# A change to a kernel

A Trainium2 kernel in Tile for eight cores. Each change is traced through the code before it is run; then its result is given, and at the end why.

## The inputs

From the reference program:

~~~python
kernel_name = 'mk_prb_d1_jaxref_r8_0d6f52'
_drawn_inputs = setup_float32
def setup_float32(seed: int=0):
    np.random.seed(seed)
    _w = jnp.asarray
    def _L0_attn_setup():
        import jax, jax.numpy as jnp
        import numpy as np
        DIM_IN, DIM_K, DIM_V, N_QUERY = (128, 128, 128, 8)
        def _kaiming_uniform(key, shape):
            fan_in = shape[-2] if len(shape) > 1 else shape[-1]
            gain = 1.0 / np.sqrt(3.0)
            bound = gain * np.sqrt(3.0 / fan_in)
            return jax.random.uniform(key, shape, jnp.float32, -bound, bound)
        key = jax.random.key(0)
        kx, kq, kk, kv, ko = jax.random.split(key, 5)
        x = jax.random.normal(kx, (4, 256, DIM_IN), dtype=jnp.float32)
        proj_q = _kaiming_uniform(kq, (N_QUERY, DIM_IN, DIM_K))
        proj_k = _kaiming_uniform(kk, (DIM_IN, DIM_K))
        proj_v = _kaiming_uniform(kv, (DIM_IN, DIM_V))
        proj_o = _kaiming_uniform(ko, (N_QUERY, DIM_IN, DIM_V))
        return {'x': x, 'proj_q': proj_q, 'proj_k': proj_k, 'proj_v': proj_v, 'proj_o': proj_o}
    _L0_attn_in = _L0_attn_setup()
    def _L0_ffn_setup():
        import jax, jax.numpy as jnp
        import numpy as np
        A, M, H = (4, 128, 128)
        E, N = (8, 512)
        key = jax.random.key(0)
        kx, k1, k2 = jax.random.split(key, 3)
        x = jax.random.normal(kx, (A, M, H), dtype=jnp.float32)
        w1 = jax.random.normal(k1, (E, H, N), dtype=jnp.float32) * 0.02
        w2 = jax.random.normal(k2, (E, N, H), dtype=jnp.float32) * 0.02
        return {'x': x, 'w1': w1, 'w2': w2}
    _L0_ffn_in = _L0_ffn_setup()
    _d = {'L0_attn_x': _L0_attn_in['x'], 'L0_attn_proj_q': _L0_attn_in['proj_q'], 'L0_attn_proj_k': _L0_attn_in['proj_k'], 'L0_attn_proj_v': _L0_attn_in['proj_v'], 'L0_attn_proj_o': _L0_attn_in['proj_o'], 'L0_ffn_w1': _L0_ffn_in['w1'], 'L0_ffn_w2': _L0_ffn_in['w2']}
    _x0 = _d['L0_attn_x']
    _d['L0_attn_x'] = jax.random.normal(jax.random.fold_in(jax.random.key(0), 1), (8, 1024, 128), dtype=_x0.dtype)
    del _x0
    return _d
def setup_float32(seed=0):
    import zlib
    import numpy as np
    out = dict(_drawn_inputs(seed))
    spreads = {}
    factors = {}
    for name, (base, spread) in spreads.items():
        noise = np.random.default_rng([zlib.crc32(name.encode()), seed]).standard_normal(out[name].shape)
        drawn = base * np.exp(spread * noise) if base else spread * noise
        out[name] = jnp.asarray(drawn.astype(out[name].dtype))
    for name, factor in factors.items():
        out[name] = (out[name] * factor).astype(out[name].dtype)
    return out
def setup_inputs():
    return {k: jnp.asarray(v).astype(jnp.bfloat16) for k, v in setup_float32(0).items()}
~~~

## The kernel

This version passes the check below.

~~~python
from contextlib import ExitStack
import concourse.bass as bass
from concourse import mybir
from concourse.libnrt import PhysicalAddress, get_dma_mask_from_physical, logical_to_physical_core_id
from concourse.masks import make_identity
BF = mybir.dt.bfloat16
F32 = mybir.dt.float32
ACT = mybir.ActivationFunctionType
ALU = mybir.AluOpType
ET = mybir.EngineType
CORES = ("core_a", "core_b", "hbm")
NH = 8
NB = 8
CB = 2
NC = NB // CB
CQ = CB * 128
SHIFT = 50.0
LIMIT = 110.0 ** 2
AX = mybir.AxisListType.X
GROUP = [list(range(8))]
def input_shard_spec():
    return {
        "L0_attn_x": (CORES, None, None),
        "L0_ffn_w1": (CORES, None, None),
        "L0_ffn_w2": (CORES, None, None),
    }
def kernel(tc, ins, outs):
    nc = tc.nc
    x = ins["L0_attn_x"][0].rearrange("(p j) d -> p j d", j=NB)
    wq, wk = ins["L0_attn_proj_q"], ins["L0_attn_proj_k"]
    wv, wo = ins["L0_attn_proj_v"], ins["L0_attn_proj_o"]
    w1, w2 = ins["L0_ffn_w1"][0], ins["L0_ffn_w2"][0]
    out = outs[0][:, :, :].rearrange("r (p j) d -> p r (j d)", j=NB)
    with ExitStack() as ctx:
        const = ctx.enter_context(tc.sbuf_pool(name="const", bufs=1))
        ptp = ctx.enter_context(tc.sbuf_pool(name="ptp", bufs=4))
        small = ctx.enter_context(tc.sbuf_pool(name="small", bufs=4))
        ring = ctx.enter_context(tc.psum_pool(name="ring", bufs=3))
        accp = ctx.enter_context(tc.psum_pool(name="accp", bufs=2))
        def ctile(shape, dt, name):
            return const.tile(shape, dt, name=name)
        xt = ctile([128, NB, 128], BF, "xt")
        wk_t = ctile([128, 128], BF, "wk_t")
        wv_t = ctile([128, 128], BF, "wv_t")
        wo_t = ctile([128, 4, 2, 128], BF, "wo_t")
        wq_t = ctile([128, NH, 128], BF, "wq_t")
        w1_t = ctile([128, 512], BF, "w1_t")
        w2_t = ctile([128, 4, 128], BF, "w2_t")
        wor = wo[:, :, :].rearrange("(a two) d v -> a (two d) v", two=2).rearrange("a (p e) v -> p a e v", e=2)
        wqr = wq[:, :, :].rearrange("h d k -> d h k")
        nc.sync.dma_start(out=xt[:, 0:4], in_=x[:, 0:4])
        nc.scalar.dma_start(out=xt[:, 4:8], in_=x[:, 4:8])
        nc.sync.dma_start(out=wo_t[:], in_=wor)
        nc.scalar.dma_start(out=wv_t[:], in_=wv[:, :])
        nc.scalar.preload_act_table_set("natural_log_exp_and_others")
        nc.sync.dma_start(out=wk_t[:], in_=wk[:, :])
        nc.sync.dma_start(out=wq_t[:, 0:4], in_=wqr[:, 0:4])
        nc.sync.dma_start(out=wq_t[:, 4:8], in_=wqr[:, 4:8])
        nc.sync.dma_start(out=w1_t[:], in_=w1[:, :])
        nc.sync.dma_start(out=w2_t[:], in_=w2[:, :].rearrange("(c n) h -> n c h", n=128))
        warm = ctile([128, 512], BF, "warm")
        nc.vector.memset(warm[:], 0.0)
        eps_t = ctile([128, 1], F32, "eps_t")
        nc.vector.memset(eps_t[:], 1e-5)
        ident = ctile([128, 128], BF, "ident")
        make_identity(nc, ident[:])
        va = ctile([128, NB, NH, 130], BF, "va")
        nc.gpsimd.memset(va[:, :, :, 128:129], 1.0)
        ones = ctile([128, 1], BF, "ones")
        nc.vector.memset(ones[:], 1.0)
        mean_w = ctile([128, 1], BF, "mean_w")
        nc.vector.memset(mean_w[:], 1.0 / 512)
        xn = ctile([128, NB, 128], BF, "xn")
        xnT = ctile([128, NB, 128], BF, "xnT")
        xnTf = xnT[:].rearrange("p j t -> p (j t)")
        kT = ctile([128, NB, 128], BF, "kT")
        qT = ctile([128, NH, 1024], BF, "qT")
        sq = ctile([128, NH, 1024], BF, "sq")
        sqk = ctile([128, 1024], BF, "sqk")
        safe = ctile([128, 4], F32, "safe")
        good = ctile([128, 1], mybir.dt.int32, "good")
        xbar = ctile([128, 1], BF, "xbar")
        nkbar = ctile([128, 1], F32, "nkbar")
        yacc = ctile([128, NB, 128], F32, "yacc")
        yout = ctile([128, NB, 128], BF, "yout")
        every = ctile([128, NC, 8, CQ], BF, "every")
        woT = ctile([128, 1152], BF, "woT")
        bw = ctile([128, NH, 128], BF, "bw")
        ge = ctile([128, 128], BF, "ge")
        gall = ctile([128, 8, 128], BF, "gall")
        g_t = ctile([128, 128], BF, "g_t")
        def slot(dt=F32):
            return ring.tile([128, 1024], dt, name="slot", tag="slot")
        def flat(ap):
            return ap.rearrange("p a b -> p (a b)")
        cc = ctx.enter_context(tc.collective(replica_groups=GROUP, shared_outs=[gall[:], every[:]], sems=1 + NC))
        ctx.enter_context(tc.manual_schedule(engines={ET.PE, ET.Activation, ET.DVE, ET.SP}))
        st = ctile([128, NB, 6], F32, "st")
        mv = ctile([128, NB, 2], F32, "mv")
        lnv = ctile([128, NB], F32, "lnv")
        rstd = ctile([128, NB], F32, "rstd")
        def stats(js):
            for j in js:
                nc.vector.bn_stats(st[:, j], xt[:, j])
        def aggr(js):
            for j in js:
                nc.vector.bn_aggr(mv[:, j], st[:, j])
            sl = slice(js[0], js[-1] + 1)
            nc.scalar.activation(lnv[:, sl], mv[:, sl, 1], ACT.Ln, bias=eps_t[:])
            nc.scalar.activation(rstd[:, sl], lnv[:, sl], ACT.Exp, scale=-0.5)
        def apply(js):
            for j in js:
                nc.vector.tensor_scalar(xn[:, j], xt[:, j], mv[:, j, 0:1], rstd[:, j:j + 1],
                                        ALU.subtract, ALU.mult)
        def transposes(u):
            xps[u] = slot(BF)
            for i in range(4):
                nc.tensor.transpose(xps[u][:, i * 128:(i + 1) * 128], xn[:, 4 * u + i], ident[:])
        def evac_transposes(u):
            nc.vector.tensor_copy(xnTf[:, u * 512:(u + 1) * 512], xps[u][:, 0:512])
        xps = {}
        def evac_to(eng, dst, src):
            if eng == "a":
                nc.scalar.copy(dst, src)
            else:
                nc.vector.tensor_copy(dst, src)
        def wo_transposes(u):
            ps = slot(BF)
            if u == 0:
                nc.tensor.transpose(ps[:, 0:128], wv_t[:], ident[:])
            for i in range(4):
                nc.tensor.transpose(ps[:, 128 + i * 128:256 + i * 128], wo_t[:, 2 * u + i // 2, i % 2], ident[:])
            if u == 0:
                nc.scalar.copy(woT[:, 0:640], ps[:, 0:640])
            else:
                nc.vector.tensor_copy(woT[:, 640:1152], ps[:, 128:640])
        def bw_half(u):
            ps = slot()
            rhs = woT[:, 128 + u * 512:640 + u * 512].rearrange("v (a e p) -> v a p e", a=2, e=2)
            nc.tensor.matmul(ps[:, 0:512], woT[:, 0:128], rhs, start=True, stop=True)
            evac_to("v" if u else "a", flat(bw[:, 4 * u:4 * u + 4]), ps[:, 0:512])
        ps = slot()
        for i in range(7):
            nc.tensor.matmul(ps[:, 0:512], warm[:, 0:128], warm[:], start=True, stop=True)
        stats(range(0, 4))
        aggr(range(0, 4))
        stats(range(4, 8))
        wo_transposes(0)
        apply(range(0, 4))
        transposes(0)
        bw_half(0)
        aggr(range(4, 8))
        evac_transposes(0)
        kps = accp.tile([128, 512], F32, name="acc", tag="acc")
        for j in range(4):
            nc.tensor.matmul(kps[:, 0:1], xn[:, j], mean_w[:], start=(j == 0), stop=(j == 3))
        nc.vector.tensor_copy(xbar[:], kps[:, 0:1])
        nc.tensor.matmul(kps[:, 1:2], wk_t[:], xbar[:], start=True, stop=True)
        nc.vector.tensor_scalar(nkbar[:], kps[:, 1:2], -1.0, None, ALU.mult)
        items = []
        def keys(u):
            ps = accp.tile([128, 512], F32, name="acc", tag="acc")
            nc.tensor.matmul(ps[:], wk_t[:], xnTf[:, u * 512:(u + 1) * 512], start=True, stop=True)
            nc.scalar.activation(flat(kT[:, 4 * u:4 * u + 4]), ps[:], ACT.Identity, bias=nkbar[:])
        def square(eng, dst, src):
            eng.tensor_tensor(dst, src, src, ALU.mult)
        def q_item(c, u, eng, sq_eng=None):
            def fill(ps):
                for i in range(4):
                    nc.tensor.matmul(ps[:, i * CQ:(i + 1) * CQ], wq_t[:, 4 * u + i], xnTf[:, c * CQ:(c + 1) * CQ],
                                     start=True, stop=True)
            def evac(ps):
                q = qT[:, 4 * u:4 * u + 4, c * CQ:(c + 1) * CQ]
                evac_to(eng, q, ps[:].rearrange("p (h q) -> p h q", h=4))
                if sq_eng:
                    square(sq_eng, sq[:, 4 * u:4 * u + 4, c * CQ:(c + 1) * CQ], q)
            items.append((fill, evac, None))
        def v_item(t, u, eng):
            def fill(ps):
                for i in range(2):
                    nc.tensor.matmul(ps[:, i * 512:(i + 1) * 512], xnT[:, 2 * t + i], flat(bw[:, 4 * u:4 * u + 4]),
                                     start=True, stop=True)
            def evac(ps):
                evac_to(eng, va[:, 2 * t:2 * t + 2, 4 * u:4 * u + 4, 0:128],
                        ps[:].rearrange("p (j h d) -> p j h d", j=2, h=4))
            items.append((fill, evac, None))
        def run(item):
            ps = slot()
            item[0](ps)
            item[1](ps)
        nm = ctile([128, 5], BF, "nm")
        nmax = ctile([128, 5], F32, "nmax")
        def norms(ps, col, blocks):
            n = len(blocks)
            for i, b in enumerate(blocks):
                nc.tensor.matmul(ps[:, i:i + 1], b, ones[:], start=True, stop=True)
            nc.vector.reduce_max(nm[:, col:col + 1], ps[:, 0:n], axis=AX)
        def decide(ps, cols):
            n = len(cols)
            for i, c in enumerate(cols):
                nc.tensor.matmul(ps[:, 128 + i * 128:256 + i * 128], nm[:, c:c + 1].to_broadcast([128, 128]), ident[:],
                                 start=True, stop=True)
            nc.vector.reduce_max(nmax[:, cols[0]:cols[-1] + 1],
                                 ps[:, 128:128 + n * 128].rearrange("p (k t) -> p k t", k=n), axis=AX)
            k = cols[-1] - 1
            nc.vector.tensor_scalar(safe[:, k:k + 1], nmax[:, k + 1:k + 2], nmax[:, 0:1], LIMIT, ALU.mult, ALU.is_le)
        def q_squares(h0, h1, c):
            return [sq[:, h, q * 128:(q + 1) * 128] for h in range(h0, h1) for q in range(c * CB, (c + 1) * CB)]
        def bound_items(k, blocks):
            items.append((lambda ps: norms(ps, k + 1, blocks), lambda ps: None, None))
            items.append((lambda ps: decide(ps, [k + 1]), lambda ps: None, None))
        accs = {}
        def s_item(h, c, s):
            state = {}
            def fill(ps):
                for i in range(4):
                    nc.tensor.matmul(ps[:, i * CQ:(i + 1) * CQ], kT[:, s * 4 + i], qT[:, h, c * CQ:(c + 1) * CQ],
                                     start=True, stop=True)
            def evac(ps):
                state["pt"] = pt = ptp.tile([128, 4, CQ], BF, name="pt", tag="pt")
                nc.scalar.activation(flat(pt[:]), ps[:], ACT.Exp, bias=-SHIFT, scale=safe[:, c + h // 4:c + h // 4 + 1] if c == 0 else (safe[:, 2:3] if c == 1 else 1.0))
            def post():
                pt = state["pt"]
                if s == 0:
                    accs[h, c] = accp.tile([128, 512], F32, name="acc", tag="acc")
                acc = accs[h, c]
                for i in range(4):
                    kb = s * 4 + i
                    for qb in range(CB):
                        nc.tensor.matmul(acc[:, qb * 129:(qb + 1) * 129], pt[:, i, qb * 128:(qb + 1) * 128],
                                         va[:, kb, h, 0:129], start=(kb == 0 and qb == 0),
                                         stop=(kb == NB - 1 and qb == CB - 1), skip_group_check=True)
                if s == 1:
                    finish(h, c)
            items.append((fill, evac, post))
        def ffn_fill(ps):
            for j in range(NB):
                nc.tensor.matmul(ps[:, j * 128:(j + 1) * 128], xnT[:, j], g_t[:], start=True, stop=True)
        def ffn_item():
            def evac(ps):
                nc.vector.tensor_tensor(flat(yacc[:, 0:CB]), ps[:, 0:CQ], flat(yacc[:, 0:CB]), ALU.add)
                nc.vector.tensor_tensor(flat(yacc[:, CB:NB]), ps[:, CQ:1024], flat(xt[:, CB:NB]), ALU.add)
            items.append((ffn_fill, evac, None))
        def slow_path():
            ps = slot()
            ffn_fill(ps)
            nc.vector.tensor_tensor(flat(yacc[:]), ps[:], flat(xt[:]), ALU.add)
            m = ctile([128, 1], F32, "slow_m")
            r = ctile([128, 1], F32, "slow_r")
            pb = ctile([128, NB, 128], BF, "slow_p")
            pT = ctile([128, NB, 128], BF, "slow_pT")
            vh = ctile([128, NB, 130], BF, "slow_v")
            qh = ctile([128, 1024], BF, "slow_q")
            with tc.For_i(0, NH) as h:
                nc.vector.tensor_copy(vh[:], va[:, :, bass.ds(h, 1), :].rearrange("p k o d -> p k (o d)"))
                nc.vector.tensor_copy(qh[:], qT[:, bass.ds(h, 1), :].rearrange("p o q -> p (o q)"))
                for b in range(NB):
                    ps = slot()
                    for u in range(2):
                        nc.tensor.matmul(ps[:, u * 512:(u + 1) * 512], qh[:, b * 128:(b + 1) * 128],
                                         flat(kT[:, 4 * u:4 * u + 4]), start=True, stop=True)
                    nc.vector.reduce_max(m[:], ps[:], axis=AX, negate=True)
                    nc.scalar.activation(flat(pb[:]), ps[:], ACT.Exp, bias=m[:])
                    pp = slot(BF)
                    for kb in range(NB):
                        nc.tensor.transpose(pp[:, kb * 128:(kb + 1) * 128], pb[:, kb], ident[:])
                    nc.vector.tensor_copy(flat(pT[:]), pp[:])
                    acc = accp.tile([128, 512], F32, name="acc", tag="acc")
                    for kb in range(NB):
                        nc.tensor.matmul(acc[:, 0:129], pT[:, kb], vh[:, kb, 0:129],
                                         start=(kb == 0), stop=(kb == NB - 1))
                    nc.vector.reciprocal(r[:], acc[:, 128:129])
                    nc.vector.scalar_tensor_tensor(yacc[:, b], acc[:, 0:128], r[:], yacc[:, b], ALU.mult, ALU.add)
            nc.vector.tensor_copy(yout[:, 0:CB], yacc[:, 0:CB])
            nc.vector.memset(kT[:], 0.0)
            nc.vector.memset(va[:, :, :, 0:128], 0.0)
        def finish(h, c):
            acc = accs.pop((h, c))
            rl = small.tile([128, CB], F32, name="rl", tag="rl")
            a = acc[:, 0:CB * 129].rearrange("p (j d) -> p j d", j=CB)
            nc.vector.reciprocal(rl[:], a[:, :, 128])
            for i in range(CB):
                b = c * CB + i
                prev = xt[:, b] if c == 0 and h == 0 else yacc[:, b]
                nc.vector.scalar_tensor_tensor(yout[:, b] if h == NH - 1 else yacc[:, b],
                                               a[:, i, 0:128], rl[:, i:i + 1], prev, ALU.mult, ALU.add)
            if h == NH - 1 and c > 0:
                if c == 1:
                    gather(0)
                gather(c)
        def ffn_weights():
            w1T = ctile([128, 4, 128], BF, "w1T")
            ps = slot(BF)
            for c in range(4):
                nc.tensor.transpose(ps[:, c * 128:(c + 1) * 128], w1_t[:, c * 128:(c + 1) * 128], ident[:])
            nc.vector.tensor_copy(flat(w1T[:]), ps[:, 0:512])
            def second():
                ps = slot()
                for c in range(4):
                    nc.tensor.matmul(ps[:, 0:128], w1T[:, c], w2_t[:, c], start=(c == 0), stop=(c == 3))
                nc.vector.tensor_copy(ge[:], ps[:, 0:128])
                inc = cc.remote_dma_broadcast_einops(gall[:], ge[:], remote_sem=cc.sems[0], repeat="R p f -> S p R f")
                cc.wait_inc(cc.sems[0], inc, acquire=[gall[:]])
            def third():
                gs = ctile([128, 4, 128], F32, "gs")
                nc.vector.tensor_tensor(gs[:], gall[:, 0:4], gall[:, 4:8], ALU.add)
                nc.vector.tensor_tensor(gs[:, 0:2], gs[:, 0:2], gs[:, 2:4], ALU.add)
                nc.vector.tensor_tensor(g_t[:], gs[:, 0], gs[:, 1], ALU.add)
            second.third = third
            return second
        def gather(c):
            mine = flat(yout[:, c * CB:(c + 1) * CB])
            cols = slice(c * CQ, (c + 1) * CQ)
            nc.sync.dma_start(out=out[:, 0, cols], in_=mine)
            for arm in tc.SwitchCoreId([ET.Pool, ET.SP], n=256):
                rank = arm.logical % 8
                phys = [logical_to_physical_core_id(arm.logical - rank + r, arm.node_id_4) for r in range(8)]
                root = [p for p in range(128) if physical(p, arm.node_id_4) == arm.logical - rank][0]
                masks = {}
                for r in range(1, 8):
                    p = [p for p in range(128) if physical(p, arm.node_id_4) == arm.logical - rank + r][0]
                    masks[r] = get_dma_mask_from_physical(p, root)
                if rank == 0:
                    total = sum(bin(m).count("1") for m in masks.values())
                    cc.wait_inc(cc.sems[1 + c], total, acquire=[every[:, c]])
                    nc.sync.dma_start(out=out[:, 1:8, cols], in_=every[:, c, 1:8])
                else:
                    pa = PhysicalAddress.from_phys(root, node_id=arm.node_id_4)
                    cc.remote_dma(every[:, c, rank], mine, remote_sem=cc.sems[1 + c],
                                  pid=pa.pnc, routing_id=pa.rid, dma_engine_mask=masks[rank])
        def physical(p, node):
            from concourse.libnrt import physical_to_logical_core_id
            return physical_to_logical_core_id(p, node)
        keys(0)
        apply(range(4, 8))
        q_item(0, 0, "a")
        run(items.pop())
        v_item(0, 0, "a")
        first_v = items.pop()
        vps = slot()
        first_v[0](vps)
        transposes(1)
        evac_transposes(1)
        keys(1)
        square(nc.vector, sq[:, 0:4, 0:CQ], qT[:, 0:4, 0:CQ])
        square(nc.vector, sqk[:], flat(kT[:]))
        first_v[1](vps)
        v_item(1, 0, "a")
        run(items.pop())
        bps = accp.tile([128, 512], F32, name="acc", tag="acc")
        norms(bps, 1, q_squares(0, 4, 0))
        norms(bps, 0, [sqk[:, i * 128:(i + 1) * 128] for i in range(8)])
        wo_transposes(1)
        decide(bps, [0, 1])
        bw_half(1)
        s_item(0, 0, 0)
        v_item(2, 0, "v")
        v_item(3, 0, "v")
        s_item(0, 0, 1)
        q_item(0, 1, "a", nc.vector)
        s_item(1, 0, 0)
        s_item(1, 0, 1)
        v_item(0, 1, "v")
        s_item(2, 0, 0)
        v_item(1, 1, "a")
        s_item(2, 0, 1)
        bound_items(1, q_squares(4, 8, 0))
        v_item(2, 1, "v")
        s_item(3, 0, 0)
        v_item(3, 1, "v")
        s_item(3, 0, 1)
        s_item(4, 0, 0)
        q_item(1, 0, "v", nc.gpsimd)
        s_item(4, 0, 1)
        s_item(5, 0, 0)
        q_item(1, 1, "v", nc.gpsimd)
        s_item(5, 0, 1)
        s_item(6, 0, 0)
        s_item(6, 0, 1)
        ffn_item()
        s_item(7, 0, 0)
        bound_items(2, q_squares(0, 8, 1))
        s_item(7, 0, 1)
        for h in range(NH):
            s_item(h, 1, 0)
            if h < 4:
                q_item(2 + h // 2, h % 2, "v", nc.gpsimd)
            s_item(h, 1, 1)
            if h == 6:
                bound_items(3, q_squares(0, 8, 2) + q_squares(0, 8, 3))
        check_at = len(items) - 1
        for c in range(2, NC):
            for h in range(NH):
                s_item(h, c, 0)
                s_item(h, c, 1)
        D = 2
        n = len(items)
        for i in range(n + D):
            if i < n:
                fill, evac, _ = items[i]
                ps = slot()
                fill(ps)
                evac(ps)
            if i == check_at:
                nc.vector.tensor_reduce(safe[:, 3:4], safe[:], axis=AX, op=ALU.min)
                nc.vector.tensor_copy(good[:], safe[:, 3:4])
                ok = nc.values_load(good[0:1, 0:1], min_val=0, max_val=1)
                with tc.If(ok == 0, preferred_fallthrough_block=False):
                    slow_path()
            if i >= D and items[i - D][2]:
                items[i - D][2]()
            if i == 10:
                second = ffn_weights()
            if i == 12:
                second()
            if i == 24:
                second.third()
~~~

## The check

Each version is built for the chip and then run in the instruction-level simulator with its race detector on. The run must end, and the outputs must be finite and agree with the reference within bounds. A version can fail by a data race, a semaphore race, a deadlock, NaN or inf, wrong values, a read of memory that it has not written, or a refusal by the build. The simulator fills memory that was never written with NaN and refuses most reads of bytes that still belong to an earlier tile. Tile gives a tile its slot at its first write; tiles of one tag take their slots in the order in which the code first writes them, while other ready work may be reordered; a deadlock over slots is found when the kernel is built. The race detector takes semaphore waits and drains, with what follows from them, as order. Queue order serves between TensorE's matmuls and transposes, except in the row-tile case below; on another engine it does not order a compute instruction's write after an earlier compute instruction's read, whatever the distance. It also counts as data races, when nothing orders them, two engines on one PSUM bank and 32-partition quadrant, reads included; two matmuls from different row tiles of one tiling mode into one bank and quadrant; and two Pool instructions in which different Q7 cores both read or both write the same 16 partitions, the cores being counted from each operand's start partition. A wait on an engine's compute instruction covers its earlier compute instructions. Most reads of SBUF or PSUM bytes last written under another tensor's name are refused, padding included.

## Change 1, to the kernel above

~~~diff
--- before.py
+++ after.py
@@ -148,8 +148,8 @@
         wo_transposes(0)
         apply(range(0, 4))
         transposes(0)
+        aggr(range(4, 8))
         bw_half(0)
-        aggr(range(4, 8))
         evac_transposes(0)
         kps = accp.tile([128, 512], F32, name="acc", tag="acc")
         for j in range(4):
@@ -175,14 +175,14 @@
                 if sq_eng:
                     square(sq_eng, sq[:, 4 * u:4 * u + 4, c * CQ:(c + 1) * CQ], q)
             items.append((fill, evac, None))
-        def v_item(t, u, eng):
+        def v_item(g, t, eng):
             def fill(ps):
-                for i in range(2):
-                    nc.tensor.matmul(ps[:, i * 512:(i + 1) * 512], xnT[:, 2 * t + i], flat(bw[:, 4 * u:4 * u + 4]),
+                for i in range(4):
+                    nc.tensor.matmul(ps[:, i * 256:(i + 1) * 256], xnT[:, 4 * t + i], flat(bw[:, 2 * g:2 * g + 2]),
                                      start=True, stop=True)
             def evac(ps):
-                evac_to(eng, va[:, 2 * t:2 * t + 2, 4 * u:4 * u + 4, 0:128],
-                        ps[:].rearrange("p (j h d) -> p j h d", j=2, h=4))
+                evac_to(eng, va[:, 4 * t:4 * t + 4, 2 * g:2 * g + 2, 0:128],
+                        ps[:].rearrange("p (j h d) -> p j h d", j=4, h=2))
             items.append((fill, evac, None))
         def run(item):
             ps = slot()
@@ -190,25 +190,27 @@
             item[1](ps)
         nm = ctile([128, 5], BF, "nm")
         nmax = ctile([128, 5], F32, "nmax")
-        def norms(ps, col, blocks):
+        def norms(ps, col, blocks, at=0, start=True):
             n = len(blocks)
             for i, b in enumerate(blocks):
-                nc.tensor.matmul(ps[:, i:i + 1], b, ones[:], start=True, stop=True)
-            nc.vector.reduce_max(nm[:, col:col + 1], ps[:, 0:n], axis=AX)
-        def decide(ps, cols):
+                nc.tensor.matmul(ps[:, at + i:at + i + 1], b, ones[:], start=start, stop=True, skip_group_check=not start)
+            nc.vector.reduce_max(nm[:, col:col + 1], ps[:, at:at + n], axis=AX)
+        def decide(ps, cols, at=0, start=True):
             n = len(cols)
             for i, c in enumerate(cols):
-                nc.tensor.matmul(ps[:, 128 + i * 128:256 + i * 128], nm[:, c:c + 1].to_broadcast([128, 128]), ident[:],
-                                 start=True, stop=True)
+                nc.tensor.matmul(ps[:, at + i * 128:at + 128 + i * 128], nm[:, c:c + 1].to_broadcast([128, 128]),
+                                 ident[:], start=start, stop=True, skip_group_check=not start)
             nc.vector.reduce_max(nmax[:, cols[0]:cols[-1] + 1],
-                                 ps[:, 128:128 + n * 128].rearrange("p (k t) -> p k t", k=n), axis=AX)
+                                 ps[:, at:at + n * 128].rearrange("p (k t) -> p k t", k=n), axis=AX)
             k = cols[-1] - 1
             nc.vector.tensor_scalar(safe[:, k:k + 1], nmax[:, k + 1:k + 2], nmax[:, 0:1], LIMIT, ALU.mult, ALU.is_le)
         def q_squares(h0, h1, c):
             return [sq[:, h, q * 128:(q + 1) * 128] for h in range(h0, h1) for q in range(c * CB, (c + 1) * CB)]
-        def bound_items(k, blocks):
-            items.append((lambda ps: norms(ps, k + 1, blocks), lambda ps: None, None))
-            items.append((lambda ps: decide(ps, [k + 1]), lambda ps: None, None))
+        SPARE = CB * 129
+        hooks = {}
+        def bound_hooks(k, blocks, at, then):
+            hooks[at] = lambda acc: norms(acc, k + 1, blocks, SPARE, False)
+            hooks[then] = lambda acc: decide(acc, [k + 1], SPARE, False)
         accs = {}
         def s_item(h, c, s):
             state = {}
@@ -230,6 +232,8 @@
                         nc.tensor.matmul(acc[:, qb * 129:(qb + 1) * 129], pt[:, i, qb * 128:(qb + 1) * 128],
                                          va[:, kb, h, 0:129], start=(kb == 0 and qb == 0),
                                          stop=(kb == NB - 1 and qb == CB - 1), skip_group_check=True)
+                if (h, c, s) in hooks:
+                    hooks[h, c, s](acc)
                 if s == 1:
                     finish(h, c)
             items.append((fill, evac, post))
@@ -252,7 +256,7 @@
             vh = ctile([128, NB, 130], BF, "slow_v")
             qh = ctile([128, 1024], BF, "slow_q")
             with tc.For_i(0, NH) as h:
-                nc.vector.tensor_copy(vh[:], va[:, :, bass.ds(h, 1), :].rearrange("p k o d -> p k (o d)"))
+                nc.vector.tensor_copy(vh[:, :, 0:129], va[:, :, bass.ds(h, 1), 0:129].rearrange("p k o d -> p k (o d)"))
                 nc.vector.tensor_copy(qh[:], qT[:, bass.ds(h, 1), :].rearrange("p o q -> p (o q)"))
                 for b in range(NB):
                     ps = slot()
@@ -331,8 +335,8 @@
         def physical(p, node):
             from concourse.libnrt import physical_to_logical_core_id
             return physical_to_logical_core_id(p, node)
+        apply(range(4, 8))
         keys(0)
-        apply(range(4, 8))
         q_item(0, 0, "a")
         run(items.pop())
         v_item(0, 0, "a")
@@ -341,53 +345,50 @@
         first_v[0](vps)
         transposes(1)
         evac_transposes(1)
+        square(nc.vector, sqk[:, 0:512], flat(kT[:, 0:4]))
         keys(1)
         square(nc.vector, sq[:, 0:4, 0:CQ], qT[:, 0:4, 0:CQ])
-        square(nc.vector, sqk[:], flat(kT[:]))
-        first_v[1](vps)
-        v_item(1, 0, "a")
-        run(items.pop())
+        square(nc.vector, sqk[:, 512:1024], flat(kT[:, 4:8]))
         bps = accp.tile([128, 512], F32, name="acc", tag="acc")
         norms(bps, 1, q_squares(0, 4, 0))
-        norms(bps, 0, [sqk[:, i * 128:(i + 1) * 128] for i in range(8)])
-        wo_transposes(1)
-        decide(bps, [0, 1])
-        bw_half(1)
+        norms(bps, 0, [sqk[:, i * 128:(i + 1) * 128] for i in range(8)], 64)
+        decide(bps, [0, 1], 128)
+        first_v[1](vps)
         s_item(0, 0, 0)
+        v_item(0, 1, "v")
+        s_item(0, 0, 1)
+        s_item(1, 0, 0)
+        q_item(0, 1, "a", nc.vector)
+        s_item(1, 0, 1)
+        v_item(1, 0, "v")
+        s_item(2, 0, 0)
+        v_item(1, 1, "v")
+        s_item(2, 0, 1)
+        bound_hooks(1, q_squares(4, 8, 0), (2, 0, 0), (3, 0, 0))
+        s_item(3, 0, 0)
         v_item(2, 0, "v")
-        v_item(3, 0, "v")
-        s_item(0, 0, 1)
-        q_item(0, 1, "a", nc.vector)
-        s_item(1, 0, 0)
-        s_item(1, 0, 1)
-        v_item(0, 1, "v")
-        s_item(2, 0, 0)
-        v_item(1, 1, "a")
-        s_item(2, 0, 1)
-        bound_items(1, q_squares(4, 8, 0))
+        s_item(3, 0, 1)
         v_item(2, 1, "v")
-        s_item(3, 0, 0)
-        v_item(3, 1, "v")
-        s_item(3, 0, 1)
         s_item(4, 0, 0)
         q_item(1, 0, "v", nc.gpsimd)
         s_item(4, 0, 1)
+        v_item(3, 0, "v")
         s_item(5, 0, 0)
-        q_item(1, 1, "v", nc.gpsimd)
+        v_item(3, 1, "v")
         s_item(5, 0, 1)
+        q_item(1, 1, "a", nc.gpsimd)
         s_item(6, 0, 0)
         s_item(6, 0, 1)
+        bound_hooks(2, q_squares(0, 8, 1), (6, 0, 0), (7, 0, 0))
+        s_item(7, 0, 0)
         ffn_item()
-        s_item(7, 0, 0)
-        bound_items(2, q_squares(0, 8, 1))
         s_item(7, 0, 1)
         for h in range(NH):
             s_item(h, 1, 0)
             if h < 4:
                 q_item(2 + h // 2, h % 2, "v", nc.gpsimd)
             s_item(h, 1, 1)
-            if h == 6:
-                bound_items(3, q_squares(0, 8, 2) + q_squares(0, 8, 3))
+        bound_hooks(3, q_squares(0, 8, 2) + q_squares(0, 8, 3), (5, 1, 0), (6, 1, 0))
         check_at = len(items) - 1
         for c in range(2, NC):
             for h in range(NH):
@@ -402,13 +403,18 @@
                 fill(ps)
                 evac(ps)
             if i == check_at:
-                nc.vector.tensor_reduce(safe[:, 3:4], safe[:], axis=AX, op=ALU.min)
-                nc.vector.tensor_copy(good[:], safe[:, 3:4])
                 ok = nc.values_load(good[0:1, 0:1], min_val=0, max_val=1)
                 with tc.If(ok == 0, preferred_fallthrough_block=False):
                     slow_path()
             if i >= D and items[i - D][2]:
                 items[i - D][2]()
+            if i == check_at - 1:
+                nc.vector.tensor_reduce(safe[:, 3:4], safe[:], axis=AX, op=ALU.min)
+                nc.vector.tensor_copy(good[:], safe[:, 3:4])
+            if i == 3:
+                wo_transposes(1)
+            if i == 5:
+                bw_half(1)
             if i == 10:
                 second = ffn_weights()
             if i == 12:
~~~

### Trace

1. The hunks, in order.
   - `aggr(range(4, 8))` moves ahead of `bw_half(0)`.
   - `v_item(g, t)` now covers a head pair and four key blocks (`ps`, `bw`, `va`).
   - `norms` and `decide` gain `at` and `start`.
   - `bound_items` becomes `bound_hooks`, which write columns from 258 of a live `acc` bank.
   - `post` calls the hooks.
   - `slow_path` copies 129 of the 130 columns into `vh`.
   - `apply(range(4, 8))` precedes `keys(0)`, and `sqk` is squared in halves.
   - The item order is new, and `wo_transposes(1)` and `bw_half(1)` move to i == 3 and i == 5.
   - The `safe` reduction moves to `check_at - 1`.

2. Prologue moves. `stats(range(4, 8))` still precedes both moved calls, so `st` is written before `bn_aggr`. `keys(0)` needs `xnTf[:, 0:512]` and `nkbar`, both made earlier. `sqk[:, 0:512]` reads `kT[:, 0:4]` after `keys(0)`, and the other half follows `keys(1)`. Every reader follows its writer.

3. `v_item` geometry. The four matmuls go to columns 0, 256, 512 and 768, with 256 columns each from `flat(bw[:, 2*g:2*g+2])`. Two share a bank, each with start=True. The Trainium skill's PSUM page says that start clears written bits and not data, and neither matmul accumulates, so both results stand. The evacuation reads column j*256 + h*128 + d, which fits `"p (j h d) -> p j h d", j=4, h=2`. With t at most 1 the last block is 7. All eight (g, t) pairs appear, (0,0) as `first_v`.

4. Item indices: 0 s(0,0,0), 1 v(0,1), 2 s(0,0,1), 3 s(1,0,0), 4 q(0,1), 5 s(1,0,1), 6 v(1,0), 7 s(2,0,0), 8 v(1,1), 9 s(2,0,1), 10 s(3,0,0), 11 v(2,0), 12 s(3,0,1), 13 v(2,1), 14 s(4,0,0), 15 q(1,0), 16 s(4,0,1), 17 v(3,0), 18 s(5,0,0), 19 v(3,1), 20 s(5,0,1), 21 q(1,1), 22 and 23 s(6,0,·), 24 s(7,0,0), 25 ffn, 26 s(7,0,1). Chunk 1 runs from 27 to 46, and `check_at` is 46.

5. Is any `va` block read before it is written? A post runs two trips after its item. Head 0: post at trip 2 uses `first_v`, and at trip 4 uses v(0,1) from trip 1. Head 2: posts at 9 and 11, items 6 and 8. Head 4: posts at 16 and 18, items 11 and 13. Head 6: posts at 24 and 25, items 17 and 19. Column 128 comes from the Pool memset. For `bw[:, 4:8]`, the transposes follow trip 3 and `bw_half(1)` follows trip 5, while v(2,0) first reads at trip 11. Closed.

6. Can a hook's start=False matmul add onto stale data? `acc` is [128, 512] F32, exactly one bank. Its first matmul has `start=(kb == 0 and qb == 0)` and writes 128 partitions, so it clears the bits of the bank in all four quadrants. The accumulators set bits in columns 0 to 257 only, and `SPARE` is 258. `norms` writes 258 to 265 for k = 1, to 273 for k = 2, and to 289 for k = 3. `decide` writes 258 to 385 in another head's tile, whose own start cleared it. All these writes overwrite. The later s = 1 matmuls lack start and still accumulate in 0 to 257. `stop=True` has no effect on the bits, and the group check is skipped. VectorE reads only columns just written under that tile, and Tile orders the DVE read against the next PE write of the bank.

7. Are the bounds ready in time?
   - k = 1: `norms` runs at trip 9 after q(0,1) at 4, `decide` at trip 12, and `safe[:, 1:2]` is first used at 14.
   - k = 2: `norms` at 24 after items 15 and 21, `decide` at 26, first use at 27.
   - k = 3: q items at 28, 31, 34 and 37. s(5,1,0) is item 41, so `norms` is at 43; s(6,1,0) is 43, so `decide` is at 45. The reduction at i == 45 stands below the post call, so it sees `safe[:, 3:4]`, and the load of `good` comes at 46.

8. `bps`: columns 0 to 7, then 64 to 71, then 128 to 383, all inside one bank and in order on PE. `nmax[:, 0:2]` is written before `safe[:, 0:1]`.

9. FFN: `second.third()` ends trip 24 and `ffn_fill` reads `g_t` at 25. The addition into `yacc[:, 0:CB]` precedes `finish(7, 0)` at trip 28, and `yacc[:, CB:NB]` is set before `finish(0, 1)` at trip 31.

10. Can slots deadlock? Ring tiles in order: warm, wo, xps0, bw, q, vps, xps1, item 0. Items 0 and 1 need slots of the ring; the evacuations of q, xps1 and vps are all emitted earlier. Two banks times three plus two for `accp` make eight. Only one `acc` is open at a time in the fast path.

11. What does the check at trip 46 now find open? The removed bound items used to leave s(6,1,1) posted by then. Now item 44 is posted after the `If`, so `acc` of (6, 1) is live across it with its s = 0 half holding real values. If the slow path ran, `finish(6, 1)` would add that half to a complete `yacc`: wrong for chunk 1. For slots, the slow loop keeps one free `acc` slot, and each of its tiles is read before the next, so a free-pool allocator proceeds.

12. Is the slow path taken? Rows of `xn` have squared norm about 128 and the weights have variance 1/384, so |q|² and |k|² are near 43 with a spread of roughly 8. Extremes near 80 and 70 give a product near 5600 against 12100. `good` should be 1, and the fault of step 11 is not executed.

13. The slow copy: `va[:, :, bass.ds(h, 1), 0:129]` merges `o` of count 1 with `d`. The strides are no longer contiguous (130 against 129), but a count of 1 makes the merge harmless. Whether the builder objects is not printed. The narrower copy drops column 129, which nothing writes, and later matmuls read `vh` only to 129.

14. Pool squares still span all 128 partitions from start 0, so each core keeps its own share. q(1,1) evacuates on ScalarE and its square waits for that write through Tile.

15. Weighing. The fault in step 11 is real but lies behind a branch these inputs should not take. The remaining doubts are the size-1 merge and a live `acc` across the `If` at build. The riskiest new access is the hook's write into the spare columns, closed by `start=(kb == 0 and qb == 0)` clearing the bank. The forecast is a pass.

Verdict before the run: it passes the check (chance of passing: 79 in 100).

### Result

The version deadlocked.

~~~text
concourse.bass_interp.DeadlockException: Deadlock detected!
Tile acc_1067 (needed by I-1021, BassTileConditionalBlock from kernel.py::407) is waiting for a slot of tag 'acc' (without tag= or offset=, a tile's tag is its name) of pool 'accp' (bufs=2); only 1 of that tag's slots is held (by acc_986), but this control-flow block can't start until as many are free as its body uses.
If the tiles on a line above must be live at the same time, raise bufs= for their tag or give some of them another tag.
Core 0, ins I-1263, InstMatmult from kernel.py::232 deadlocked waiting for instruction I-1262, InstMemset from kernel.py::280 to complete in instruction I-1263
Core 0, ins I-1263, InstMatmult from kernel.py::232 deadlocked waiting for instruction I-1021, BassTileConditionalBlock from kernel.py::407 to start in instruction I-1263
Core 0, ins I-1264, InstMatmult from kernel.py::232 deadlocked waiting for instruction I-1262, InstMemset from kernel.py::280 to complete in instruction I-1264
Core 0, ins I-1264, InstMatmult from kernel.py::232 deadlocked waiting for instruction I-1263, InstMatmult from kernel.py::232 to start in instruction I-1264
Core 0, ins I-1265, InstMatmult from kernel.py::232 deadlocked waiting for instruction I-1264, InstMatmult from kernel.py::232 to start in instruction I-1265
Core 0, ins I-1266, InstMatmult from kernel.py::232 deadlocked waiting for instruction I-1265, InstMatmult 
~~~

## Trying a fix

Step 11 names the fault but wrongly clears the slots: acc_986 is likely its open (6, 1) tile, acc_1067 one in the `If` (I-1021), which needs both of `bufs=2` free. I-1263, cut list included, waits behind it. Running item 44's post first frees the slot and corrects the sum.

~~~diff
--- before.py
+++ after.py
@@ -403,10 +403,10 @@
                 fill(ps)
                 evac(ps)
+            if i >= D and items[i - D][2]:
+                items[i - D][2]()
             if i == check_at:
                 ok = nc.values_load(good[0:1, 0:1], min_val=0, max_val=1)
                 with tc.If(ok == 0, preferred_fallthrough_block=False):
                     slow_path()
-            if i >= D and items[i - D][2]:
-                items[i - D][2]()
             if i == check_at - 1:
                 nc.vector.tensor_reduce(safe[:, 3:4], safe[:], axis=AX, op=ALU.min)
~~~

At trip 46 the post of item 44 runs `finish(6, 1)` before the `If`, and item 45 opens the (7, 1) tile only at trip 47, so both `acc` slots are free. The ring tile of item 46 is already evacuated, and `good` is still written at trip 45. The remaining risk is a second fault hidden by the deadlock, chiefly in the spare-column hooks or the new item order. Steps 5, 6 and 7 hold on recount, so a pass is likely. Chance of passing: 86 in 100.

The patched version passed the check.

The run confirms that the reordered trip 46 builds and passes on these inputs; by the estimate of step 12 the slow path is not taken, so the run is no test of the corrected sum in it, and the patched version was not run on a chip. The patch cures the fault for the check. It gives up only the place of one post, item 44's, behind the `If`, and keeps the rest of the change.

## Why change 1 failed

When a tag's open tiles are not used in its body, as with `acc` here, a conditional block starts only when as many slots of that tag are free as its body uses, as the message states, and whether the branch is taken makes no difference. Before the change the two entries of `bound_items(3, ...)` lay between s(6,1,1) and s(7,1,0), so `finish(6, 1)` ran on trip `check_at - 2` and no `acc` tile was open at the block. After it, that post falls on trip `check_at`, below the `If`, so the tile of (6, 1) holds one of the two slots that the block needs.

On a chip. The build stops while the instructions are being ordered, so no program exists and nothing reaches a chip.

The trace in hindsight. Step 11 reached the right place: the removed bound items and the open `acc` of (6, 1). It then closed the slot question with "the slow loop keeps one free `acc` slot, and each of its tiles is read before the next, so a free-pool allocator proceeds". That assumed that the body takes slots one by one as they come free. A conditional is scheduled as one unit, and the instructions that would release the tile come after it. `bufs=2` for `accp`, the eight `acc` tiles per trip of the slow loop and the post line below the `If` were all printed.

Step 12 then set aside the wrong-value fault of step 11 because the branch should not be taken, which holds for the values but not for the slots. The build must place the block either way. Step 15 kept a live `acc` across the `If` as a remaining doubt but ranked the spare columns above it.

The second fault of step 11, a half sum added after a taken slow path, is also absent from the patched version by its order, since `finish(6, 1)` now precedes the block. The runs shown do not test that, since by step 12 these inputs should not take the branch.

To carry over. When a change drops or moves entries in a software-pipelined list, recount which PSUM tiles are open at each conditional block. Tiles that the block's body does not use and whose last use comes after the block must leave free as many slots of their tag as the body uses, even if the branch is never taken.
